# A change to a kernel

A Trainium2 kernel in Tile for eight cores. Each change is traced through the code before it is run; then its result is given, and at the end why.

## The inputs

The reference program's inputs, by name, type and shape, before any split over the cores:

~~~text
x: bfloat16 [4, 192, 128, 128]
L0_conv_w_qkv: bfloat16 [768, 192, 1, 1]
L0_conv_w_dw: bfloat16 [768, 1, 3, 3]
L0_conv_w_proj: bfloat16 [192, 192, 1, 1]
L0_conv_w_fc1: bfloat16 [12, 192, 1, 1]
L0_conv_b_fc1: bfloat16 [12]
L0_conv_w_fc2: bfloat16 [192, 12, 1, 1]
L0_conv_b_fc2: bfloat16 [192]
L0_conv_temperature: bfloat16 [8, 1, 1]
L1_conv_pos_w: bfloat16 [192, 1, 3, 3]
L1_conv_pos_b: bfloat16 [192]
L1_conv_qkv_w: bfloat16 [576, 192]
L1_conv_proj_w: bfloat16 [192, 192]
~~~

## The kernel

This version passes the check below. Parts that the changes do not touch are left out, as marked.

~~~python
import contextlib
import numpy as np
import concourse.bass as bass
import concourse.tile as tile
from concourse import mybir
from concourse.replica_groups import get_cc_xor_peer_info
BF = mybir.dt.bfloat16
F32 = mybir.dt.float32
ACTF = mybir.ActivationFunctionType
ALU = mybir.AluOpType
AX = mybir.AxisListType
PSUM = bass.MemoryType.PSUM
DRAM = bass.MemoryType.DRAM
GROUPS = [list(range(8))]
NPIX = 128 * 128
def input_shard_spec():
    return {"x": (("core_a", "core_b"), None, None, None)}
def _consts():
    ident = np.eye(128, dtype=np.float32)
    ones4 = np.zeros((128, 4), np.float32)
    for p in range(128):
        ones4[p, 2 * (p // 64) + (p % 64) // 32] = 1.0
# ... lines 23 to 35 left out
def kernel(tc, ins, outs):
    nc = tc.nc
    out = outs[0]
    mm = nc.tensor.matmul
    V, S, G, Q = nc.vector, nc.scalar, nc.gpsimd, nc.sync
# ... lines 41 to 48 left out
    es = contextlib.ExitStack()
    with es:
        cst = es.enter_context(tc.tile_pool(name="cst", bufs=1))
        ar = es.enter_context(tc.tile_pool(name="arena", bufs=1))
        dr = es.enter_context(tc.tile_pool(name="dr", bufs=1, space=DRAM))
        ppx = tc.tile_pool(name="pp", bufs=2)
        pp = ppx.__enter__()
        pm = es.enter_context(tc.tile_pool(name="pm", bufs=3, space=PSUM))
        def C(shape, dt, name):
            return cst.tile(shape, dt, name=name)
        def T(shape, dt, name):
            return pp.tile(shape, dt, name=name, bufs=1)
        x_sb = ar.tile([128, 3, 38, 128], BF, name="x_sb", offset=0)
        v_sb = ar.tile([128, 3, 36, 128], BF, name="v_sb", offset=29184)
        u_sb = ar.tile([128, 6, 33, 130], BF, name="u_sb", offset=57344)
        vp_sb = ar.tile([128, 3, 38, 130], BF, name="vp_sb", offset=108832)
        bdV = ar.tile([128, 3, 3, 128], BF, name="bdV", offset=138496)
        wqkT = ar.tile([128, 3, 384], BF, name="wqkT", offset=140800)
        dwW = ar.tile([128, 6, 6, 128], BF, name="dwW", offset=143104)
        wlT = ar.tile([128, 3, 192], BF, name="wlT", offset=152320)
        w_qkv = ins["L0_conv_w_qkv"].rearrange("o c a b -> o (c a b)")
        w_dw = ins["L0_conv_w_dw"].rearrange("o c a b -> o (c a b)")
        identf = C([128, 128], F32, "identf")
        ident = C([128, 128], BF, "ident")
        Q.dma_start(out=identf[:], in_=t_id[:, :])
        V.tensor_copy(ident[:], identf[:])
        nqk = T([64, 6, 192], BF, "nqk")
        wdwb = T([128, 6, 9], BF, "wdwb")
        cc = 0
        while cc < 192:
            n = min(48 - cc % 48, 64 - cc % 64)
            g, r = divmod(cc, 96)
            row = 48 * g + r if r < 48 else 192 + 48 * g + r - 48
            c, p = divmod(cc, 64)
            for e in range(2):
                Q.dma_start(out=nqk[p:p + n, c + 3 * e, :], in_=w_qkv[row + 96 * e:row + 96 * e + n, :])
            for e in range(2):
                for h in range(2):
                    S.dma_start(out=wdwb[64 * h + p:64 * h + p + n, c + 3 * e, :],
                                in_=w_dw[row + 96 * e:row + 96 * e + n, :])
            cc += n
        xin = ins["x"]
        mk = C([128, 2], F32, "mk")
        imk = C([128, 2], F32, "imk")
        def xload(h, i0, n, base, step):
            for k in range(3):
                a = xin[0, 64 * k:64 * k + 64, bass.ds(s * step + base, n), :]
                Q.dma_start(out=x_sb[64 * h:64 * h + 64, k, i0:i0 + n, :], in_=a)
# ... lines 97 to 99 left out
        Q.dma_start(out=mk[:], in_=t_msk[bass.ds(pid, 1), :].rearrange("a (p t) -> (a p) t", t=2))
# ... lines 101 to 109 left out
        ones4 = C([128, 4], BF, "ones4")
        Q.dma_start(out=ones4f[:], in_=t_ones4[:, :])
        V.tensor_copy(ones4[:], ones4f[:])
        def dupT(nat, o_part, permute=False):
            dup = pp.tile([128, 3, 2, 64], BF, name="dup", tag="dup", bufs=3)
            src = nat.rearrange("o (k i) -> o k i", k=3)
            if permute:
                for h in range(2):
                    for hd in range(2):
                        V.tensor_copy(
                            dup[:o_part, :, h, :].rearrange("o k (d e) -> o k d e", e=2)[:, :, :, hd],
                            src[:, :, 32 * hd:32 * hd + 32])
            else:
                V.tensor_copy(dup[:o_part], src.unsqueeze(2).broadcast_to([o_part, 3, 2, 64]))
            ps = pm.tile([128, 3, 128], BF, name="psT", tag="mm")
            for k in range(3):
                nc.tensor.transpose(ps[:, k, :o_part], dup[:o_part, k].rearrange("o a b -> o (a b)"),
                                    ident[:o_part, :o_part])
            return ps
        def dw_mats(dst, w, nch):
            for blk in range(2):
                for a in range(2):
# ... lines 132 to 148 left out
        def natload(src, name):
            t = pp.tile([64, 3, 192], BF, name=name, tag="nat", bufs=3)
            G.dma_start(out=t[:], in_=src.rearrange("(m o) c -> o m c", o=64))
            return t
        def build_bd(nat, bd, permute=False):
            G.memset(bd[:], 0.0)
            for m in range(3):
                ps = dupT(nat[:, m, :], 64, permute)
                S.copy(bd[0:64, :, m, 0:64], ps[0:64, :, 0:64])
                S.copy(bd[64:128, :, m, 64:128], ps[64:128, :, 0:64])
        def build_dup(nat, wd):
            for m in range(3):
                ps = dupT(nat[:, m, :], 64)
                S.copy(wd[:, :, 64 * m:64 * m + 64], ps[:, :, 0:64])
# ... lines 163 to 165 left out
        def dwload(src, name, eng):
            b = pp.tile([128, 3, 9], BF, name=name + "b", tag="dwb", bufs=2)
            f = C([128, 3, 9], F32, name)
            v = src.rearrange("(m o) t -> o m t", o=64)
            eng.dma_start(out=b[0:64], in_=v)
            eng.dma_start(out=b[64:128], in_=v)
            V.tensor_copy(f[:], b[:])
            return f
        wv_dw = dwload(w_dw[384:576, :], "wv_dw", S)
        pd = tc.tile_pool(name="pd", bufs=2, space=PSUM)
        pdp = pd.__enter__()
        pg = tc.tile_pool(name="pg", bufs=1, space=PSUM)
        pgp = pg.__enter__()
        gram = pgp.tile([96, 4, 96], F32, name="gram")
        def u_group(g):
            n = 4 if g < 4 else 1
            halves = (0, 1) if g < 4 else (1,)
            for c in range(6):
                ps = {h: pm.tile([128, 512], F32, name=f"psu{h}", tag="mm") for h in halves}
                for k in range(3):
                    for h in halves:
                        hs = slice(64 * h, 64 * h + 64)
                        j = 4 * g + 16 * h if g < 4 else 32
                        i0 = 2 * j + 4 if h == 0 else 2 * j - 32
                        for b in range(2):
                            mm(ps[h][64 * b:64 * b + 64, :n * 128], lhsT=wqkT[hs, k, 64 * c:64 * c + 64],
                               rhs=x_sb[hs, k, i0 + b:i0 + b + 2 * n - 1:2, :], start=(k == 0), stop=(k == 2))
                for h in halves:
                    j = 4 * g + 16 * h if g < 4 else 32
                    S.copy(u_sb[:, c, j:j + n, 1:129],
                           ps[h][:, :n * 128].rearrange("p (a b) -> p a b", b=128))
        def vp_group(p0, n):
            for m in range(3):
                ps = pm.tile([128, 512], F32, name="psv", tag="mm")
                for k in range(3):
                    mm(ps[:, :n * 128], lhsT=bdV[:, k, m, :], rhs=x_sb[:, k, p0:p0 + n, :],
                       start=(k == 0), stop=(k == 2))
                S.copy(vp_sb[:, m, p0:p0 + n, 1:129],
                       ps[:, :n * 128].rearrange("p (a b) -> p a b", b=128))
        nrow = [0]
        def dw_pair(j):
            qt = pp.tile([128, 2, 384], BF, name="qt", tag="qt", bufs=3)
            ps = pdp.tile([128, 8, 128], F32, name="psd", tag="psd")
            for c in range(6):
                for n in range(6):
                    blk, dx = divmod(n, 3)
                    mm(ps[:, c, :], lhsT=u_sb[:, c, j + blk, dx:dx + 128], rhs=dwW[:, c, n, :],
                       start=(n == 0), stop=(n == 5))
            S.copy(qt[:].rearrange("p b (c i) -> p c b i", c=6),
                   ps[:, 0:6, :].rearrange("p c (b i) -> p c b i", b=2))
            for b in range(2):
                for g in range(4):
                    a = qt[:, b, 96 * g:96 * g + 96]
                    mm(gram[:, g, :], lhsT=a, rhs=a, start=(nrow[0] == 0), stop=(nrow[0] == 255),
                       skip_group_check=True)
                    nrow[0] += 1
        def dw_v(m, r0, rows):
            d = v_sb[:, m, r0:r0 + rows, :]
            for n, t in enumerate((0, 1, 2, 3, 5, 6, 7, 8, 4)):
                dy, dx = divmod(t, 3)
                sv = vp_sb[:, m, r0 + dy:r0 + dy + rows, dx:dx + 128]
                if n == 0:
                    V.tensor_scalar(d, sv, wv_dw[:, m, t:t + 1], None, op0=ALU.mult)
                else:
                    tmp = ar.tile([128, 9, 128], BF, name="tmp", tag="tmp", bufs=3, offset=153472)
                    if n in (2, 5, 8):
                        S.activation(tmp[:, :rows], sv, ACTF.Copy, scale=wv_dw[:, m, t:t + 1])
                    else:
                        V.tensor_scalar(tmp[:, :rows], sv, wv_dw[:, m, t:t + 1], None, op0=ALU.mult)
                    V.tensor_tensor(d, d, tmp[:, :rows], op=ALU.add)
        vgroups = [(4 * j, 4) for j in range(9)] + [(36, 2)]
        u_group(0)
        vp_group(*vgroups[0])
        vp_group(*vgroups[1])
        vp_group(*vgroups[2])
        vn = 3
        for g in range(4):
            if g < 3:
                u_group(g + 1)
            else:
                u_group(4)
# ... lines 247 to 252 left out
            for n, j in enumerate(js):
                dw_pair(j)
                if n % 4 == 2 and vn < 10:
                    vp_group(*vgroups[vn])
                    vn += 1
            while vn < min(10, 3 + 3 * (g + 1)):
                vp_group(*vgroups[vn])
                vn += 1
            for m in range(3):
                dw_v(m, 9 * g, 9)
        RS = T([128, 3, 3, 38], F32, "RS")
        V.tensor_reduce(RS[:, :, 1, :], x_sb[:], axis=AX.X, op=ALU.add)
        V.tensor_tensor(RS[:, :, 0, :], RS[:, :, 1, :], x_sb[:, :, :, 127], op=ALU.subtract)
        V.tensor_tensor(RS[:, :, 2, :], RS[:, :, 1, :], x_sb[:, :, :, 0], op=ALU.subtract)
        TW = T([128, 3, 3, 3], F32, "TW")
        for dy in range(3):
            V.tensor_reduce(TW[0:64, :, dy, :], RS[0:64, :, :, 4 + dy:36 + dy], axis=AX.X, op=ALU.add)
            V.tensor_reduce(TW[64:128, :, dy, :], RS[64:128, :, :, dy:dy + 32], axis=AX.X, op=ALU.add)
        TWb = T([128, 3, 9], BF, "TWb")
        V.tensor_copy(TWb[:], TW[:].rearrange("p k a b -> p k (a b)"))
        nl = T([96, 2, 192], BF, "nl")
        G.dma_start(out=nl[:], in_=w_qkv[576:768, :].rearrange("(m o) c -> o m c", o=96))
        for m in range(2):
            ps = dupT(nl[:, m, :], 96)
            S.copy(wlT[:, :, 96 * m:96 * m + 96], ps[:, :, :96])
        wldb = T([96, 2, 9], BF, "wldb")
        G.dma_start(out=wldb[:], in_=w_dw[576:768, :].rearrange("(m o) t -> o m t", o=96))
        ex = T([96, 386], F32, "ex")
        psz = pm.tile([96, 2, 9], F32, name="psz", tag="mm")
# ... lines 282 to 289 left out
        every = ar.tile([96, 8, 386], F32, name="every", offset=57344)
        with tc.collective(replica_groups=GROUPS, shared_outs=[every[:]], sems=1) as cl:
            inc = cl.remote_dma_broadcast_einops(every[:], ex[:], remote_sem=cl.sems[0],
                                                 repeat="R p f -> S p R f")
            cl.wait_inc(cl.sems[0], inc, acquire=[every[:]])
        w1 = ins["L1_conv_qkv_w"]
        wpD = C([128, 3, 192], BF, "wpD")
        wPD = C([128, 3, 192], BF, "wPD")
        wqD = C([128, 3, 192], BF, "wqD")
        wkD = C([128, 3, 192], BF, "wkD")
        bdO = C([128, 3, 3, 128], BF, "bdO")
# ... lines 301 to 304 left out
        isel = ar.tile([96, 2, 3, 2, 64], F32, name="isel", offset=160384)
        G.dma_start(out=isel[:].rearrange("p a b c d -> p (a b c d)"), in_=t_isel[:, :])
        wpTd = T([96, 2, 3, 2, 64], BF, "wpTd")
        wpT48 = T([48, 4, 192], BF, "wpT48")
        ps = pm.tile([96, 2, 3, 64], BF, name="psp", tag="mm")
# ... lines 310 to 314 left out
        ps = pm.tile([48, 4, 3, 64], BF, name="psp2", tag="mm")
# ... lines 316 to 332 left out
        pb = C([128, 3], F32, "pb")
# ... lines 334 to 338 left out
        G.dma_start(out=nf1[:], in_=ins["L0_conv_w_fc1"].rearrange("o c a b -> o (c a b)"))
        nf2 = T([96, 2, 12], BF, "nf2")
        G.dma_start(out=nf2[:], in_=ins["L0_conv_w_fc2"].rearrange("(m o) c a b -> o m (c a b)", o=96))
        b1b = T([12, 1], BF, "b1b")
        G.dma_start(out=b1b[:], in_=ins["L0_conv_b_fc1"].rearrange("(o u) -> o u", u=1))
        b2b = T([96, 2], BF, "b2b")
        G.dma_start(out=b2b[:], in_=ins["L0_conv_b_fc2"].rearrange("(m o) -> o m", o=96))
# ... lines 346 to 349 left out
        ps = pm.tile([96, 2, 12], BF, name="psf", tag="mm")
# ... lines 351 to 353 left out
        ps = pm.tile([12, 2, 96], BF, name="psf2", tag="mm")
# ... lines 355 to 362 left out
        G.dma_start(out=hm[:], in_=t_hm[:, :])
        vpid = V.partition_id()
        b2 = (vpid // 2) * 2
        gs = T([96, 386], F32, "gs")
        V.tensor_tensor(gs[:], every[:, bass.ds(b2, 1), :].squeeze(1),
                        every[:, bass.ds(b2 + 1, 1), :].squeeze(1), op=ALU.add)
        G4 = gs[:, 0:384].rearrange("p (g c) -> p g c", g=4)
        dtmp = ar.tile([96, 4, 96], F32, name="dtmp", offset=163456)
# ... lines 371 to 376 left out
        S1 = ar.tile([96, 4, 96], F32, name="S1", offset=164992)
        V.tensor_tensor(S1[:], G4, rn[:].unsqueeze(2).broadcast_to([96, 4, 96]), op=ALU.mult)
        psS = pm.tile([96, 4, 96], F32, name="psS", tag="mm")
# ... lines 380 to 393 left out
        AB = ar.tile([48, 4, 192], BF, name="AB", offset=166528)
        AB2 = ar.tile([48, 4, 3, 2, 64], BF, name="AB2", offset=168064)
# ... lines 396 to 400 left out
        for m in range(3):
            psP = pm.tile([128, 192], F32, name="psP", tag="mm")
# ... lines 403 to 408 left out
        ps1 = pm.tile([12, 1], F32, name="ps1", tag="mm")
# ... lines 410 to 413 left out
        ps2 = pm.tile([96, 2], F32, name="ps2", tag="mm")
# ... lines 415 to 422 left out
        psc = pm.tile([128, 3], F32, name="psc", tag="mm")
# ... lines 424 to 427 left out
        ycst = C([128, 3], F32, "ycst")
        V.tensor_copy(ycst[:], psc[:])
        ppx.__exit__(None, None, None)
        pg.__exit__(None, None, None)
        pd.__exit__(None, None, None)
        y_sb = ar.tile([128, 3, 36, 130], BF, name="y_sb", offset=57344)
        z_sb = ar.tile([128, 3, 35, 128], BF, name="z_sb", offset=85504)
        G.memset(y_sb[:, :, :, 0:1], 0.0)
        G.memset(y_sb[:, :, :, 129:130], 0.0)
        def y_group(g):
            n = 4 if g < 4 else 2
            for m in range(3):
                ps = [pm.tile([128, 512], F32, name=f"psy{h}", tag="mm") for h in range(2)]
                for k in range(6):
                    for h in range(2):
                        hs = slice(64 * h, 64 * h + 64)
                        for b in range(2):
                            r = 8 * g + b
                            if k < 3:
                                mv = x_sb[hs, k, r + 1:r + 2 * n:2, :]
                            else:
                                mv = v_sb[hs, k - 3, r:r + 2 * n - 1:2, :]
                            wd = wpD if k < 3 else wPD
                            mm(ps[h][64 * b:64 * b + 64, :n * 128], lhsT=wd[hs, k % 3, 64 * m:64 * m + 64],
                               rhs=mv, start=(k == 0), stop=(k == 5))
                for h in range(2):
                    q0 = 18 * h + 4 * g
                    S.activation(y_sb[:, m, q0:q0 + n, 1:129],
                                 ps[h][:, :n * 128].rearrange("p (a b) -> p a b", b=128), ACTF.Identity,
                                 bias=ycst[:, m:m + 1])
        for g in (4, 0, 1, 2, 3):
# ... lines 459 to 463 left out
        def z_pairs(q0, n):
            for m in range(3):
                ps = pm.tile([128, 512], F32, name="psz", tag="mm")
                for e in range(6):
                    blk, dx = divmod(e, 3)
                    mm(ps[:, :n * 128], lhsT=zW[:, m, e, :], rhs=y_sb[:, m, q0 + blk:q0 + blk + n, dx:dx + 128],
                       start=(e == 0), stop=(e == 5))
                S.activation(z_sb[:, m, q0:q0 + n, :], ps[:, :n * 128].rearrange("p (a b) -> p a b", b=128),
                             ACTF.Identity, bias=pb[:, m:m + 1])
        def reflect(h, qd, qs_, e):
            hs = slice(64 * h, 64 * h + 64)
            zt2 = at.tile([128, 3, 128], BF, name="zt2", tag="zt2", bufs=1)
            V.tensor_scalar(zt2[hs], z_sb[hs, :, qs_, :], imk[hs, e:e + 1], None, op0=ALU.mult)
            V.scalar_tensor_tensor(z_sb[hs, :, qd, :], z_sb[hs, :, qd, :], mk[hs, e:e + 1], zt2[hs],
                                   op0=ALU.mult, op1=ALU.add)
        def z_stage(t):
            if t == 0:
                for q0, n in ((0, 4), (16, 4), (4, 3), (20, 3)):
                    z_pairs(q0, n)
                reflect(0, 1, 2, 0)
                reflect(0, 0, 3, 0)
                reflect(1, 0, 2, 0)
            else:
                z_pairs(3 + 4 * t, 4 if t < 3 else 1)
                z_pairs(19 + 4 * t, 4)
            if t == 3:
                reflect(1, 33, 32, 1)
                reflect(1, 34, 31, 1)
                reflect(0, 34, 32, 1)
        k_sb = ar.tile([128, 3, 38, 134], BF, name="k_sb", offset=0)
        vT0 = ar.tile([128, 3, 38, 2, 64], BF, name="vT0", offset=112384)
        vTs = [ar.tile([128, 2, 36, 2, 64], BF, name=f"vTs{b}", offset=o)
               for b, o in ((0, 30560), (1, 153856))]
        VOFF = (0, 10, 22)
        qs = [ar.tile([128, 3, 8, 128], BF, name=f"q{b}", offset=o) for b, o in ((0, 141568), (1, 147712))]
        psS_pool = es.enter_context(tc.tile_pool(name="psS", bufs=1, space=PSUM))
        psO_pool = es.enter_context(tc.tile_pool(name="psO", bufs=1, space=PSUM))
        at = es.enter_context(tc.tile_pool(name="at", bufs=1, reuse_waits="tile"))
        gath = [dr.tile([8, 128, 3 * 8 * 128], BF, name=f"gath{t}") for t in range(4)]
        def proj4(wd, m, evens, odds, n, dst_e, dst_o):
            pso = pm.tile([128, 512], F32, name="pso4", tag="mm")
            pse = pm.tile([128, 512], F32, name="pse4", tag="mm")
            for k in range(3):
                for ps, hh, qq in ((pso, 0, odds), (pse, 1, evens)):
                    hs = slice(64 * hh, 64 * hh + 64)
                    for h in range(2):
                        mm(ps[64 * h:64 * h + 64, :n * 128], lhsT=wd[hs, k, 64 * m:64 * m + 64],
                           rhs=z_sb[hs, k, qq[h]:qq[h] + n, :], start=(k == 0), stop=(k == 2))
            S.copy(dst_o, pso[:, :n * 128].rearrange("p (a b) -> p a b", b=128))
            S.copy(dst_e, pse[:, :n * 128].rearrange("p (a b) -> p a b", b=128))
        def stage_a(t):
            q_sb = qs[t % 2]
            vs = vTs[t % 2]
            for m in range(3):
                e0, o0 = 4 * t + 1, 4 * t + 2
                proj4(wqD, m, (e0, e0 + 16), (o0, o0 + 16), 4, q_sb[:, m, 0:8:2, :], q_sb[:, m, 1:8:2, :])
            k0 = 0 if t == 0 else 6 + 8 * t
            k1 = 14 + 8 * t
            l = k0
            while l < k1:
                n = min(4, (k1 - l) // 2)
                for m in range(3):
                    p = l // 2
                    proj4(wkD, m, (p, p + 16), (p, p + 16), n,
                          k_sb[:, m, l + 1:l + 2 * n:2, 3:131], k_sb[:, m, l:l + 2 * n - 1:2, 3:131])
                l += 2 * n
            for m in range(3):
                d = m + 1
                for e in range(1, d + 1):
                    G.tensor_copy(k_sb[:, m, k0:k1, 3 - e], k_sb[:, m, k0:k1, 3 + e])
                    G.tensor_copy(k_sb[:, m, k0:k1, 130 + e], k_sb[:, m, k0:k1, 130 - e])
            for l in range(k0, k1, 2):
                ps = [pm.tile([128, 2, 192], F32, name=f"psvT{hh}", tag="mm") for hh in range(2)]
                for h in range(2):
                    for k in range(3):
                        for hh in range(2):
                            hs = slice(64 * hh, 64 * hh + 64)
                            mm(ps[hh][:, h, :], lhsT=z_sb[hs, k, l // 2 + 16 * h, :], rhs=wv1T[hs, k, :],
                               start=(k == 0), stop=(k == 2))
                for hh in range(2):
                    S.copy(vT0[:, :, l + hh, :, :].rearrange("p m h c -> p h m c"),
                           ps[hh][:].rearrange("p h (m c) -> p h m c", m=3))
            b0 = 8 * t
            for m in range(3):
                d = m + 1
                nr = 8 + 2 * d
                src = vT0[:, m, b0 + 3 - d:b0 + 11 + d].rearrange("p r h c -> p (r h c)")
                for sg_ in range(2):
                    dst = vs[:, sg_, VOFF[m]:VOFF[m] + nr].rearrange("p r h c -> p (r h c)")
                    if sg_ == 0:
                        Q.dma_start(out=dst[d:128], in_=src[0:128 - d])
                        for e in range(d):
                            Q.dma_start(out=dst[e:e + 1], in_=src[d - e:d - e + 1])
                    else:
                        Q.dma_start(out=dst[0:128 - d], in_=src[d:128])
                        for e in range(d):
                            Q.dma_start(out=dst[127 - e:128 - e], in_=src[127 - d + e:128 - d + e])
        def stage_b(t):
            q_sb = qs[t % 2]
            vs = vTs[t % 2]
            b0 = 8 * t
            Sp = psS_pool.tile([128, 2, 512], F32, name="Sp", tag="Sp")
            for m in range(3):
                d = m + 1
                for tap in range(9):
                    ty, tx = tap // 3 - 1, tap % 3 - 1
                    pr = at.tile([128, 8, 128], BF, name="pr", tag="pr", bufs=3)
                    rr = 3 + b0 + ty * d
                    cc_ = 3 + tx * d
                    V.tensor_tensor(pr[:], q_sb[:, m], k_sb[:, m, rr:rr + 8, cc_:cc_ + 128], op=ALU.mult)
                    for i in range(8):
                        col = m * 144 + (i % 4) * 36 + tap
                        mm(Sp[:, i // 4, col:col + 28:9], lhsT=pr[:, i, :], rhs=ones4[:], start=True, stop=True)
            mxs = at.tile([128, 2, 48], F32, name="mxs", tag="mxs", bufs=1)
            e1 = ar.tile([128, 3, 32, 9], F32, name=f"e1_{t}", offset=52064)
            sms = at.tile([128, 96], F32, name="sms", tag="sms", bufs=1)
            en = ar.tile([128, 3, 9, 32], BF, name=f"en_{t}", offset=55520)
            Sv = Sp[:, :, 0:432].rearrange("p b (g t) -> p b g t", t=9)
            V.tensor_reduce(mxs[:], Sv, axis=AX.X, op=ALU.max)
            for b in range(2):
                V.tensor_tensor(e1[:, :, 16 * b:16 * b + 16, :],
                                Sv[:, b].rearrange("p (m g) t -> p m g t", m=3),
                                mxs[:, b, :].rearrange("p (m g) -> p m g", m=3).unsqueeze(3).broadcast_to([128, 3, 16, 9]),
                                op=ALU.subtract)
            S.activation(e1[:], e1[:], ACTF.Exp, scale=32.0 ** -0.5)
            V.tensor_reduce(sms[:], e1[:].rearrange("p m g t -> p (m g) t"), axis=AX.X, op=ALU.add)
            V.reciprocal(sms[:], sms[:])
            V.tensor_tensor(en[:].rearrange("p m t g -> p m g t"), e1[:],
                            sms[:].rearrange("p (m g) -> p m g", m=3).unsqueeze(3).broadcast_to([128, 3, 32, 9]),
                            op=ALU.mult)
            o_sb = at.tile([128, 3, 8, 128], BF, name="o_sb", tag="o_sb", bufs=1)
            for m in range(3):
                d = m + 1
                Op = psO_pool.tile([128, 8, 128], F32, name="Op", tag="Op")
                for tap in range(9):
                    ty, tx = tap // 3 - 1, tap % 3 - 1
                    if tx == 0:
                        r0 = b0 + 3 + ty * d
                        vv = vT0[:, m, r0:r0 + 8]
                    else:
                        r0 = VOFF[m] + d + ty * d
                        vv = vs[:, 0 if tx < 0 else 1, r0:r0 + 8]
                    pe = at.tile([128, 16, 32, 2], BF, name="pe", tag="pr2", bufs=3)
                    V.tensor_tensor(pe[:], vv.rearrange("p r h (d e) -> p (r h) d e", e=2),
                                    en[:, m, tap, :].rearrange("p (g e) -> p g e", e=2).unsqueeze(2).broadcast_to([128, 16, 32, 2]),
                                    op=ALU.mult)
                    for i in range(8):
                        mm(Op[:, i, :], lhsT=pe[:, 2 * i:2 * i + 2].rearrange("p h d e -> p (h d e)"),
                           rhs=ident[:], start=(tap == 0 and i % 4 == 0), stop=(tap == 8), skip_group_check=True)
                S.copy(o_sb[:, m], Op[:])
            ost = at.tile([128, 3, 8, 128], BF, name="ost", tag="ost", bufs=1)
            for a in range(2):
                for m in range(3):
                    ps = pm.tile([128, 512], F32, name="pso", tag="mm")
                    for k in range(3):
                        mm(ps[:], lhsT=bdO[:, k, m, :], rhs=o_sb[:, k, 4 * a:4 * a + 4, :],
                           start=(k == 0), stop=(k == 2))
                    pv = ps[:].rearrange("p (a b) -> p a b", b=128)
                    S.copy(ost[:, m, 4 * a:4 * a + 4, :], pv)
            send(t, ost)
        def store(t, src, c):
            b, sh = divmod(c, 2)
            for h in range(2):
                row = 64 * sh + 32 * h + 8 * t
                G.dma_start(
                    out=out[b, :, row:row + 8, :].rearrange("(m o) r c -> o m (r c)", o=64),
                    in_=src[64 * h:64 * h + 64, :].rearrange("o (m f) -> o m f", m=3))
        def send(t, ost):
            gt = gath[t]
            sem = cl.sems[t]
            mine = ost[:].rearrange("p m r c -> p (m r c)")
            for arm in tc.SwitchCoreId([mybir.EngineType.Pool], n=128):
                r = arm.logical % 8
                if r:
                    peer = get_cc_xor_peer_info(arm.logical, r, node_id_4=arm.node_id_4)
                    cl.remote_dma(gt[r], mine, remote_sem=sem, pid=peer.peer_pid, routing_id=peer.peer_routing_id,
                                  dma_engine_mask=peer.peer_dma_mask)
                else:
                    cl.wait_entry_barrier(synchronizes=[gt[:]])
                    store(t, mine, 0)
                    total = sum(get_cc_xor_peer_info(arm.logical + c, c, node_id_4=arm.node_id_4).peer_dma_mask.bit_count()
                                for c in range(1, 8))
                    cl.wait_inc(sem, total, acquire=[gt[:]])
                    for c in range(1, 8):
                        store(t, gt[c], c)
        with tc.collective(replica_groups=GROUPS, shared_outs=[g[:] for g in gath], sems=4) as cl:
            z_stage(0)
            stage_a(0)
            for t in range(4):
                if t < 3:
                    z_stage(t + 1)
                    stage_a(t + 1)
                stage_b(t)
~~~

## The check

Each version is built for the chip and then run in the instruction-level simulator with its race detector on. The run must end, and the outputs must be finite and agree with the reference within bounds. A version can fail by a data race, a semaphore race, a deadlock, NaN or inf, wrong values, a read of memory that it has not written, or a refusal by the build. The simulator fills memory that was never written with NaN and refuses most reads of bytes that still belong to an earlier tile. Tile gives a tile its slot at its first write; tiles of one tag take their slots in the order in which the code first writes them, while other ready work may be reordered; a deadlock over slots is found when the kernel is built. The race detector takes semaphore waits and drains, with what follows from them, as order. Queue order serves between TensorE's matmuls and transposes, except in the row-tile case below; on another engine it does not order a compute instruction's write after an earlier compute instruction's read, whatever the distance. It also counts as data races, when nothing orders them, two engines on one PSUM bank and 32-partition quadrant, reads included; two matmuls from different row tiles of one tiling mode into one bank and quadrant; and two Pool instructions in which different Q7 cores both read or both write the same 16 partitions, the cores being counted from each operand's start partition. A wait on an engine's compute instruction covers its earlier compute instructions. Most reads of SBUF or PSUM bytes last written under another tensor's name are refused, padding included.

## Change 1, to the kernel above

~~~diff
--- before.py
+++ after.py
@@ -53,7 +53,8 @@
         dr = es.enter_context(tc.tile_pool(name="dr", bufs=1, space=DRAM))
         ppx = tc.tile_pool(name="pp", bufs=2)
         pp = ppx.__enter__()
-        pm = es.enter_context(tc.tile_pool(name="pm", bufs=3, space=PSUM))
+        pmx = tc.tile_pool(name="pm", bufs=4, space=PSUM)
+        pm = pmx.__enter__()
         def C(shape, dt, name):
             return cst.tile(shape, dt, name=name)
         def T(shape, dt, name):
@@ -74,19 +75,9 @@
         V.tensor_copy(ident[:], identf[:])
         nqk = T([64, 6, 192], BF, "nqk")
         wdwb = T([128, 6, 9], BF, "wdwb")
-        cc = 0
-        while cc < 192:
-            n = min(48 - cc % 48, 64 - cc % 64)
-            g, r = divmod(cc, 96)
-            row = 48 * g + r if r < 48 else 192 + 48 * g + r - 48
-            c, p = divmod(cc, 64)
-            for e in range(2):
-                Q.dma_start(out=nqk[p:p + n, c + 3 * e, :], in_=w_qkv[row + 96 * e:row + 96 * e + n, :])
-            for e in range(2):
-                for h in range(2):
-                    S.dma_start(out=wdwb[64 * h + p:64 * h + p + n, c + 3 * e, :],
-                                in_=w_dw[row + 96 * e:row + 96 * e + n, :])
-            cc += n
+        for h in range(2):
+            S.dma_start(out=wdwb[64 * h:64 * h + 64], in_=w_dw[0:384, :].rearrange("(c o) t -> o c t", o=64))
+        Q.dma_start(out=nqk[:], in_=w_qkv[0:384, :].rearrange("(c o) i -> o c i", o=64))
         xin = ins["x"]
         mk = C([128, 2], F32, "mk")
         imk = C([128, 2], F32, "imk")
@@ -172,7 +163,7 @@
             V.tensor_copy(f[:], b[:])
             return f
         wv_dw = dwload(w_dw[384:576, :], "wv_dw", S)
-        pd = tc.tile_pool(name="pd", bufs=2, space=PSUM)
+        pd = tc.tile_pool(name="pd", bufs=3, space=PSUM)
         pdp = pd.__enter__()
         pg = tc.tile_pool(name="pg", bufs=1, space=PSUM)
         pgp = pg.__enter__()
@@ -205,14 +196,16 @@
         nrow = [0]
         def dw_pair(j):
             qt = pp.tile([128, 2, 384], BF, name="qt", tag="qt", bufs=3)
-            ps = pdp.tile([128, 8, 128], F32, name="psd", tag="psd")
-            for c in range(6):
-                for n in range(6):
-                    blk, dx = divmod(n, 3)
-                    mm(ps[:, c, :], lhsT=u_sb[:, c, j + blk, dx:dx + 128], rhs=dwW[:, c, n, :],
-                       start=(n == 0), stop=(n == 5))
-            S.copy(qt[:].rearrange("p b (c i) -> p c b i", c=6),
-                   ps[:, 0:6, :].rearrange("p c (b i) -> p c b i", b=2))
+            for e in range(2):
+                ps = pdp.tile([128, 2, 192], F32, name="psd", tag="psd")
+                for c in range(3):
+                    for n in range(6):
+                        blk, dx = divmod(n, 3)
+                        mm(ps[:, :, 64 * c:64 * c + 64], lhsT=u_sb[:, 3 * e + c, j + blk, dx:dx + 128],
+                           rhs=dwW[:, 3 * e + c, n, :].rearrange("p (b i) -> p b i", b=2),
+                           start=(n == 0), stop=(n == 5))
+                S.copy(qt[:].rearrange("p b (g t c) -> p (b g) t c", t=2, c=48)[:, :, e, :],
+                       ps[:].rearrange("p b (g c) -> p (b g) c", c=48))
             for b in range(2):
                 for g in range(4):
                     a = qt[:, b, 96 * g:96 * g + 96]
@@ -232,18 +225,45 @@
                         S.activation(tmp[:, :rows], sv, ACTF.Copy, scale=wv_dw[:, m, t:t + 1])
                     else:
                         V.tensor_scalar(tmp[:, :rows], sv, wv_dw[:, m, t:t + 1], None, op0=ALU.mult)
-                    V.tensor_tensor(d, d, tmp[:, :rows], op=ALU.add)
+                    last = V.tensor_tensor(d, d, tmp[:, :rows], op=ALU.add)
+            return last
+        def pooled():
+            RS = T([128, 3, 3, 38], F32, "RS")
+            for k in range(3):
+                for r0 in range(0, 38, 10):
+                    n = min(10, 38 - r0)
+                    p1 = ar.tile([128, 10, 64], F32, name="p1", tag="p1", bufs=1, offset=168064)
+                    p2 = ar.tile([128, 10, 32], F32, name="p2", tag="p2", bufs=1, offset=170624)
+                    xr = x_sb[:, k, r0:r0 + n, :]
+                    G.tensor_tensor(p1[:, :n], xr[:, :, 0:64], xr[:, :, 64:128], op=ALU.add)
+                    G.tensor_tensor(p2[:, :n], p1[:, :n, 0:32], p1[:, :n, 32:64], op=ALU.add)
+                    G.tensor_tensor(p1[:, :n, 0:16], p2[:, :n, 0:16], p2[:, :n, 16:32], op=ALU.add)
+                    V.tensor_reduce(RS[:, k, 1, r0:r0 + n], p1[:, :n, 0:16], axis=AX.X, op=ALU.add)
+            V.tensor_tensor(RS[:, :, 0, :], RS[:, :, 1, :], x_sb[:, :, :, 127], op=ALU.subtract)
+            V.tensor_tensor(RS[:, :, 2, :], RS[:, :, 1, :], x_sb[:, :, :, 0], op=ALU.subtract)
+            TW = T([128, 3, 3, 3], F32, "TW")
+            for dy in range(3):
+                V.tensor_reduce(TW[0:64, :, dy, :], RS[0:64, :, :, 4 + dy:36 + dy], axis=AX.X, op=ALU.add)
+                V.tensor_reduce(TW[64:128, :, dy, :], RS[64:128, :, :, dy:dy + 32], axis=AX.X, op=ALU.add)
+            TWb = T([128, 3, 9], BF, "TWb")
+            V.tensor_copy(TWb[:], TW[:].rearrange("p k a b -> p k (a b)"))
+            nl = T([96, 2, 192], BF, "nl")
+            G.dma_start(out=nl[:], in_=w_qkv[576:768, :].rearrange("(m o) c -> o m c", o=96))
+            for m in range(2):
+                ps = dupT(nl[:, m, :], 96)
+                S.copy(wlT[:, :, 96 * m:96 * m + 96], ps[:, :, :96])
+            wldb = T([96, 2, 9], BF, "wldb")
+            G.dma_start(out=wldb[:], in_=w_dw[576:768, :].rearrange("(m o) t -> o m t", o=96))
+            return TWb, wldb
         vgroups = [(4 * j, 4) for j in range(9)] + [(36, 2)]
         u_group(0)
-        vp_group(*vgroups[0])
-        vp_group(*vgroups[1])
-        vp_group(*vgroups[2])
+        for j in range(3):
+            vp_group(*vgroups[j])
         vn = 3
         for g in range(4):
-            if g < 3:
-                u_group(g + 1)
-            else:
-                u_group(4)
+            u_group(g + 1)
+            if g == 1:
+                TWb, wldb = pooled()
             if g == 0:
                 js = [0, 1, 2, 16, 17, 18]
             elif g < 3:
@@ -252,31 +272,12 @@
                 js = [11, 12, 13, 14, 15, 27, 28, 29, 30, 31]
             for n, j in enumerate(js):
                 dw_pair(j)
-                if n % 4 == 2 and vn < 10:
+                if n % 3 == 2 and vn < 8 and g < 3:
                     vp_group(*vgroups[vn])
                     vn += 1
-            while vn < min(10, 3 + 3 * (g + 1)):
-                vp_group(*vgroups[vn])
-                vn += 1
-            for m in range(3):
-                dw_v(m, 9 * g, 9)
-        RS = T([128, 3, 3, 38], F32, "RS")
-        V.tensor_reduce(RS[:, :, 1, :], x_sb[:], axis=AX.X, op=ALU.add)
-        V.tensor_tensor(RS[:, :, 0, :], RS[:, :, 1, :], x_sb[:, :, :, 127], op=ALU.subtract)
-        V.tensor_tensor(RS[:, :, 2, :], RS[:, :, 1, :], x_sb[:, :, :, 0], op=ALU.subtract)
-        TW = T([128, 3, 3, 3], F32, "TW")
-        for dy in range(3):
-            V.tensor_reduce(TW[0:64, :, dy, :], RS[0:64, :, :, 4 + dy:36 + dy], axis=AX.X, op=ALU.add)
-            V.tensor_reduce(TW[64:128, :, dy, :], RS[64:128, :, :, dy:dy + 32], axis=AX.X, op=ALU.add)
-        TWb = T([128, 3, 9], BF, "TWb")
-        V.tensor_copy(TWb[:], TW[:].rearrange("p k a b -> p k (a b)"))
-        nl = T([96, 2, 192], BF, "nl")
-        G.dma_start(out=nl[:], in_=w_qkv[576:768, :].rearrange("(m o) c -> o m c", o=96))
-        for m in range(2):
-            ps = dupT(nl[:, m, :], 96)
-            S.copy(wlT[:, :, 96 * m:96 * m + 96], ps[:, :, :96])
-        wldb = T([96, 2, 9], BF, "wldb")
-        G.dma_start(out=wldb[:], in_=w_dw[576:768, :].rearrange("(m o) t -> o m t", o=96))
+            if g < 3:
+                for m in range(3):
+                    dw_v(m, 9 * g, 9)
         ex = T([96, 386], F32, "ex")
         psz = pm.tile([96, 2, 9], F32, name="psz", tag="mm")
         for m in range(2):
@@ -292,6 +293,10 @@
             inc = cl.remote_dma_broadcast_einops(every[:], ex[:], remote_sem=cl.sems[0],
                                                  repeat="R p f -> S p R f")
             cl.wait_inc(cl.sems[0], inc, acquire=[every[:]])
+        while vn < 10:
+            vp_group(*vgroups[vn])
+            vn += 1
+        vlast = dw_v(0, 27, 9)
         w1 = ins["L1_conv_qkv_w"]
         wpD = C([128, 3, 192], BF, "wpD")
         wPD = C([128, 3, 192], BF, "wPD")
@@ -364,8 +369,11 @@
         vpid = V.partition_id()
         b2 = (vpid // 2) * 2
         gs = T([96, 386], F32, "gs")
-        V.tensor_tensor(gs[:], every[:, bass.ds(b2, 1), :].squeeze(1),
-                        every[:, bass.ds(b2 + 1, 1), :].squeeze(1), op=ALU.add)
+        gsi = V.tensor_tensor(gs[:], every[:, bass.ds(b2, 1), :].squeeze(1),
+                              every[:, bass.ds(b2 + 1, 1), :].squeeze(1), op=ALU.add)
+        tc.add_manual_dep(gsi.ins, vlast.ins.name,
+                          mybir.DependencyInfo(mybir.DependencyClass.NoSync, mybir.DependencyReason.DATA),
+                          reason="values first, while the exchange is in flight")
         G4 = gs[:, 0:384].rearrange("p (g c) -> p g c", g=4)
         dtmp = ar.tile([96, 4, 96], F32, name="dtmp", offset=163456)
         V.tensor_tensor(dtmp[:], G4, identf[:96, :96].unsqueeze(1).broadcast_to([96, 4, 96]), op=ALU.mult)
@@ -427,9 +435,13 @@
                    start=(j == 0), stop=(j == 1))
         ycst = C([128, 3], F32, "ycst")
         V.tensor_copy(ycst[:], psc[:])
+        for m in range(1, 3):
+            dw_v(m, 27, 9)
         ppx.__exit__(None, None, None)
         pg.__exit__(None, None, None)
         pd.__exit__(None, None, None)
+        pmx.__exit__(None, None, None)
+        pm = es.enter_context(tc.tile_pool(name="pm2", bufs=4, space=PSUM))
         y_sb = ar.tile([128, 3, 36, 130], BF, name="y_sb", offset=57344)
         z_sb = ar.tile([128, 3, 35, 128], BF, name="z_sb", offset=85504)
         G.memset(y_sb[:, :, :, 0:1], 0.0)
@@ -452,24 +464,29 @@
                                rhs=mv, start=(k == 0), stop=(k == 5))
                 for h in range(2):
                     q0 = 18 * h + 4 * g
-                    S.activation(y_sb[:, m, q0:q0 + n, 1:129],
-                                 ps[h][:, :n * 128].rearrange("p (a b) -> p a b", b=128), ACTF.Identity,
-                                 bias=ycst[:, m:m + 1])
-        for g in (4, 0, 1, 2, 3):
+                    d, sp = y_sb[:, m, q0:q0 + n, 1:129], ps[h][:, :n * 128].rearrange("p (a b) -> p a b", b=128)
+                    if h and g > 2:
+                        V.tensor_scalar(d, sp, ycst[:, m:m + 1], None, op0=ALU.add)
+                    else:
+                        S.activation(d, sp, ACTF.Identity, bias=ycst[:, m:m + 1])
+        def y_stage(g):
             y_group(g)
             if g == 4:
                 V.tensor_scalar(y_sb[:, :, 34:36, :], y_sb[:, :, 34:36, :], mk[:, 1:2], None, op0=ALU.mult)
             if g == 0:
                 V.tensor_scalar(y_sb[:, :, 0:2, :], y_sb[:, :, 0:2, :], mk[:, 0:1], None, op0=ALU.mult)
-        def z_pairs(q0, n):
+        def z_pairs(q0, n, dve=False):
             for m in range(3):
                 ps = pm.tile([128, 512], F32, name="psz", tag="mm")
                 for e in range(6):
                     blk, dx = divmod(e, 3)
                     mm(ps[:, :n * 128], lhsT=zW[:, m, e, :], rhs=y_sb[:, m, q0 + blk:q0 + blk + n, dx:dx + 128],
                        start=(e == 0), stop=(e == 5))
-                S.activation(z_sb[:, m, q0:q0 + n, :], ps[:, :n * 128].rearrange("p (a b) -> p a b", b=128),
-                             ACTF.Identity, bias=pb[:, m:m + 1])
+                d, sp = z_sb[:, m, q0:q0 + n, :], ps[:, :n * 128].rearrange("p (a b) -> p a b", b=128)
+                if dve:
+                    V.tensor_scalar(d, sp, pb[:, m:m + 1], None, op0=ALU.add)
+                else:
+                    S.activation(d, sp, ACTF.Identity, bias=pb[:, m:m + 1])
         def reflect(h, qd, qs_, e):
             hs = slice(64 * h, 64 * h + 64)
             zt2 = at.tile([128, 3, 128], BF, name="zt2", tag="zt2", bufs=1)
@@ -479,7 +496,7 @@
         def z_stage(t):
             if t == 0:
                 for q0, n in ((0, 4), (16, 4), (4, 3), (20, 3)):
-                    z_pairs(q0, n)
+                    z_pairs(q0, n, q0 >= 16)
                 reflect(0, 1, 2, 0)
                 reflect(0, 0, 3, 0)
                 reflect(1, 0, 2, 0)
@@ -496,11 +513,11 @@
                for b, o in ((0, 30560), (1, 153856))]
         VOFF = (0, 10, 22)
         qs = [ar.tile([128, 3, 8, 128], BF, name=f"q{b}", offset=o) for b, o in ((0, 141568), (1, 147712))]
-        psS_pool = es.enter_context(tc.tile_pool(name="psS", bufs=1, space=PSUM))
-        psO_pool = es.enter_context(tc.tile_pool(name="psO", bufs=1, space=PSUM))
+        psS_pool = es.enter_context(tc.tile_pool(name="psS", bufs=2, space=PSUM))
+        psO_pool = es.enter_context(tc.tile_pool(name="psO", bufs=2, space=PSUM))
         at = es.enter_context(tc.tile_pool(name="at", bufs=1, reuse_waits="tile"))
         gath = [dr.tile([8, 128, 3 * 8 * 128], BF, name=f"gath{t}") for t in range(4)]
-        def proj4(wd, m, evens, odds, n, dst_e, dst_o):
+        def proj4(wd, m, evens, odds, n, dst_e, dst_o, dve=False):
             pso = pm.tile([128, 512], F32, name="pso4", tag="mm")
             pse = pm.tile([128, 512], F32, name="pse4", tag="mm")
             for k in range(3):
@@ -509,14 +526,14 @@
                     for h in range(2):
                         mm(ps[64 * h:64 * h + 64, :n * 128], lhsT=wd[hs, k, 64 * m:64 * m + 64],
                            rhs=z_sb[hs, k, qq[h]:qq[h] + n, :], start=(k == 0), stop=(k == 2))
-            S.copy(dst_o, pso[:, :n * 128].rearrange("p (a b) -> p a b", b=128))
+            (V.tensor_copy if dve else S.copy)(dst_o, pso[:, :n * 128].rearrange("p (a b) -> p a b", b=128))
             S.copy(dst_e, pse[:, :n * 128].rearrange("p (a b) -> p a b", b=128))
         def stage_a(t):
             q_sb = qs[t % 2]
             vs = vTs[t % 2]
             for m in range(3):
                 e0, o0 = 4 * t + 1, 4 * t + 2
-                proj4(wqD, m, (e0, e0 + 16), (o0, o0 + 16), 4, q_sb[:, m, 0:8:2, :], q_sb[:, m, 1:8:2, :])
+                proj4(wqD, m, (e0, e0 + 16), (o0, o0 + 16), 4, q_sb[:, m, 0:8:2, :], q_sb[:, m, 1:8:2, :], t == 0)
             k0 = 0 if t == 0 else 6 + 8 * t
             k1 = 14 + 8 * t
             l = k0
@@ -525,7 +542,7 @@
                 for m in range(3):
                     p = l // 2
                     proj4(wkD, m, (p, p + 16), (p, p + 16), n,
-                          k_sb[:, m, l + 1:l + 2 * n:2, 3:131], k_sb[:, m, l:l + 2 * n - 1:2, 3:131])
+                          k_sb[:, m, l + 1:l + 2 * n:2, 3:131], k_sb[:, m, l:l + 2 * n - 1:2, 3:131], t == 0)
                 l += 2 * n
             for m in range(3):
                 d = m + 1
@@ -558,68 +575,68 @@
                         Q.dma_start(out=dst[0:128 - d], in_=src[d:128])
                         for e in range(d):
                             Q.dma_start(out=dst[127 - e:128 - e], in_=src[127 - d + e:128 - d + e])
-        def stage_b(t):
+        def scores(t, m):
             q_sb = qs[t % 2]
+            d = m + 1
+            Sp = psS_pool.tile([128, 512], F32, name="Sp", tag="Sp")
+            def tap_(tap):
+                ty, tx = tap // 3 - 1, tap % 3 - 1
+                pr = at.tile([128, 8, 128], BF, name="pr", tag="pr", bufs=8)
+                rr = 3 + 8 * t + ty * d
+                cc_ = 3 + tx * d
+                V.tensor_tensor(pr[:], q_sb[:, m], k_sb[:, m, rr:rr + 8, cc_:cc_ + 128], op=ALU.mult)
+                for i in range(8):
+                    col = i * 36 + tap
+                    mm(Sp[:, col:col + 28:9], lhsT=pr[:, i, :], rhs=ones4[:], start=True, stop=True)
+            return Sp, [lambda tap=tap: tap_(tap) for tap in range(9)]
+        def softmax1(Sp):
+            mxs = at.tile([128, 32], F32, name="mxs", tag="mxs", bufs=2)
+            e1 = ar.tile([128, 32, 9], F32, name="e1", tag="e1", bufs=2, offset=48992)
+            Sv = Sp[:, 0:288].rearrange("p (g t) -> p g t", t=9)
+            V.tensor_reduce(mxs[:], Sv, axis=AX.X, op=ALU.max)
+            V.tensor_tensor(e1[:], Sv, mxs[:].unsqueeze(2).broadcast_to([128, 32, 9]), op=ALU.subtract)
+            S.activation(e1[:], e1[:], ACTF.Exp, scale=32.0 ** -0.5)
+            return e1
+        def softmax2(e1):
+            sms = at.tile([128, 32], F32, name="sms", tag="sms", bufs=2)
+            en = ar.tile([128, 9, 32], BF, name="en", tag="en", bufs=2, offset=51296)
+            V.tensor_reduce(sms[:], e1[:], axis=AX.X, op=ALU.add)
+            V.reciprocal(sms[:], sms[:])
+            V.tensor_tensor(en[:].rearrange("p t g -> p g t"), e1[:],
+                            sms[:].unsqueeze(2).broadcast_to([128, 32, 9]), op=ALU.mult)
+            return en
+        def values(t, m, en, o_sb):
             vs = vTs[t % 2]
-            b0 = 8 * t
-            Sp = psS_pool.tile([128, 2, 512], F32, name="Sp", tag="Sp")
-            for m in range(3):
-                d = m + 1
-                for tap in range(9):
-                    ty, tx = tap // 3 - 1, tap % 3 - 1
-                    pr = at.tile([128, 8, 128], BF, name="pr", tag="pr", bufs=3)
-                    rr = 3 + b0 + ty * d
-                    cc_ = 3 + tx * d
-                    V.tensor_tensor(pr[:], q_sb[:, m], k_sb[:, m, rr:rr + 8, cc_:cc_ + 128], op=ALU.mult)
-                    for i in range(8):
-                        col = m * 144 + (i % 4) * 36 + tap
-                        mm(Sp[:, i // 4, col:col + 28:9], lhsT=pr[:, i, :], rhs=ones4[:], start=True, stop=True)
-            mxs = at.tile([128, 2, 48], F32, name="mxs", tag="mxs", bufs=1)
-            e1 = ar.tile([128, 3, 32, 9], F32, name=f"e1_{t}", offset=52064)
-            sms = at.tile([128, 96], F32, name="sms", tag="sms", bufs=1)
-            en = ar.tile([128, 3, 9, 32], BF, name=f"en_{t}", offset=55520)
-            Sv = Sp[:, :, 0:432].rearrange("p b (g t) -> p b g t", t=9)
-            V.tensor_reduce(mxs[:], Sv, axis=AX.X, op=ALU.max)
-            for b in range(2):
-                V.tensor_tensor(e1[:, :, 16 * b:16 * b + 16, :],
-                                Sv[:, b].rearrange("p (m g) t -> p m g t", m=3),
-                                mxs[:, b, :].rearrange("p (m g) -> p m g", m=3).unsqueeze(3).broadcast_to([128, 3, 16, 9]),
-                                op=ALU.subtract)
-            S.activation(e1[:], e1[:], ACTF.Exp, scale=32.0 ** -0.5)
-            V.tensor_reduce(sms[:], e1[:].rearrange("p m g t -> p (m g) t"), axis=AX.X, op=ALU.add)
-            V.reciprocal(sms[:], sms[:])
-            V.tensor_tensor(en[:].rearrange("p m t g -> p m g t"), e1[:],
-                            sms[:].rearrange("p (m g) -> p m g", m=3).unsqueeze(3).broadcast_to([128, 3, 32, 9]),
-                            op=ALU.mult)
-            o_sb = at.tile([128, 3, 8, 128], BF, name="o_sb", tag="o_sb", bufs=1)
-            for m in range(3):
-                d = m + 1
-                Op = psO_pool.tile([128, 8, 128], F32, name="Op", tag="Op")
-                for tap in range(9):
-                    ty, tx = tap // 3 - 1, tap % 3 - 1
-                    if tx == 0:
-                        r0 = b0 + 3 + ty * d
-                        vv = vT0[:, m, r0:r0 + 8]
-                    else:
-                        r0 = VOFF[m] + d + ty * d
-                        vv = vs[:, 0 if tx < 0 else 1, r0:r0 + 8]
-                    pe = at.tile([128, 16, 32, 2], BF, name="pe", tag="pr2", bufs=3)
-                    V.tensor_tensor(pe[:], vv.rearrange("p r h (d e) -> p (r h) d e", e=2),
-                                    en[:, m, tap, :].rearrange("p (g e) -> p g e", e=2).unsqueeze(2).broadcast_to([128, 16, 32, 2]),
-                                    op=ALU.mult)
-                    for i in range(8):
-                        mm(Op[:, i, :], lhsT=pe[:, 2 * i:2 * i + 2].rearrange("p h d e -> p (h d e)"),
-                           rhs=ident[:], start=(tap == 0 and i % 4 == 0), stop=(tap == 8), skip_group_check=True)
-                S.copy(o_sb[:, m], Op[:])
+            d = m + 1
+            Op = [psO_pool.tile([128, 4, 128], F32, name=f"Op{a}", tag="Op") for a in range(2)]
+            def tap_(tap):
+                ty, tx = tap // 3 - 1, tap % 3 - 1
+                if tx == 0:
+                    r0 = 8 * t + 3 + ty * d
+                    vv = vT0[:, m, r0:r0 + 8]
+                else:
+                    r0 = VOFF[m] + d + ty * d
+                    vv = vs[:, 0 if tx < 0 else 1, r0:r0 + 8]
+                pe = at.tile([128, 16, 32, 2], BF, name="pe", tag="pr", bufs=8)
+                V.tensor_tensor(pe[:], vv.rearrange("p r h (d e) -> p (r h) d e", e=2),
+                                en[:, tap, :].rearrange("p (g e) -> p g e", e=2).unsqueeze(2).broadcast_to([128, 16, 32, 2]),
+                                op=ALU.mult)
+                for i in range(8):
+                    mm(Op[i // 4][:, i % 4, :], lhsT=pe[:, 2 * i:2 * i + 2].rearrange("p h d e -> p (h d e)"),
+                       rhs=ident[:], start=(tap == 0 and i % 4 == 0), stop=(tap == 8), skip_group_check=True)
+                if tap == 8:
+                    for a in range(2):
+                        S.copy(o_sb[m][:, 4 * a:4 * a + 4, :], Op[a][:])
+            return [lambda tap=tap: tap_(tap) for tap in range(9)]
+        def outproj(t, o_sb):
             ost = at.tile([128, 3, 8, 128], BF, name="ost", tag="ost", bufs=1)
             for a in range(2):
                 for m in range(3):
                     ps = pm.tile([128, 512], F32, name="pso", tag="mm")
                     for k in range(3):
-                        mm(ps[:], lhsT=bdO[:, k, m, :], rhs=o_sb[:, k, 4 * a:4 * a + 4, :],
+                        mm(ps[:], lhsT=bdO[:, k, m, :], rhs=o_sb[k][:, 4 * a:4 * a + 4, :],
                            start=(k == 0), stop=(k == 2))
-                    pv = ps[:].rearrange("p (a b) -> p a b", b=128)
-                    S.copy(ost[:, m, 4 * a:4 * a + 4, :], pv)
+                    S.copy(ost[:, m, 4 * a:4 * a + 4, :], ps[:].rearrange("p (a b) -> p a b", b=128))
             send(t, ost)
         def store(t, src, c):
             b, sh = divmod(c, 2)
@@ -647,10 +664,43 @@
                     for c in range(1, 8):
                         store(t, gt[c], c)
         with tc.collective(replica_groups=GROUPS, shared_outs=[g[:] for g in gath], sems=4) as cl:
+            for g in (0, 1, 2, 4):
+                y_stage(g)
             z_stage(0)
+            y_stage(3)
             stage_a(0)
-            for t in range(4):
-                if t < 3:
+            Sp, cur = scores(0, 0)
+            for f in cur:
+                f()
+            e1 = softmax1(Sp)
+            for u in range(12):
+                t, m = divmod(u, 3)
+                if m == 0:
+                    o_sb = [ar.tile([128, 8, 128], BF, name=f"o_sb{k}", offset=52448 + 2048 * k) for k in range(2)]
+                    o_sb.append(at.tile([128, 8, 128], BF, name="o_sb2", tag="o_sb2", bufs=1))
+                nxt = []
+                if u < 11:
+                    Sp, nxt = scores(*divmod(u + 1, 3))
+                    nxt[0]()
+                    nxt[1]()
+                en = softmax2(e1)
+                vals = values(t, m, en, o_sb)
+                if u < 11:
+                    for sc, ev in ((2, 0), (3, 1), (4, 2), (5, None), (6, 3), (7, None), (8, 4)):
+                        nxt[sc]()
+                        if ev is not None:
+                            vals[ev]()
+                    vals[5]()
+                    vals[6]()
+                    e1 = softmax1(Sp)
+                    vals[7]()
+                    vals[8]()
+                else:
+                    for f in vals:
+                        f()
+                if m == 0 and t < 3:
                     z_stage(t + 1)
+                if m == 1 and t < 3:
                     stage_a(t + 1)
-                stage_b(t)
+                if m == 2:
+                    outproj(t, o_sb)
~~~

### Trace

1. Hunks in order.
 - `pm` becomes a hand-closed pool of 4 banks.
 - `nqk` and `wdwb` load in natural channel order.
 - `pd` becomes 3 buffers.
 - `dw_pair` uses two one-bank tiles.
 - `dw_v` returns its last instruction. `pooled()` takes the row sums, with arena tiles `p1` and `p2` on Pool.
 - The value loop is thinned; its last part moves behind the first collective, with a manual edge on `gs`.
 - `pm2` replaces `pm` before `y_sb`.
 - Some evacuations move to VectorE.
 - `psS` and `psO` get 2 buffers; attention is split by head group `m`; the driver is a 12-unit pipeline.

2. PSUM count. `psd` is [128, 2, 192] fp32, 1536 bytes, one bank. Early: pm 4 + pd 3 + gram 1 = 8. Late: pm2 4 + Sp 2 + Op 2 = 8, with `Sp` 2048 bytes and each `Op` 4·128·4 = 2048. The Trainium skill gives 8 banks, so both phases fit exactly. `pg`, `pd`, `pmx` close in reverse order of opening before `pm2` opens. The closures read the variable `pm`, so `proj4` and `y_group` get the new pool.

3. Channel order: does gram still see q and k of one head together? Formerly 48 q rows and 48 k rows alternated in the load. Now chunk c holds rows 64c..64c+63, so chunks 0-2 are q and 3-5 are k, in `nqk` and `wdwb` alike. The copy for e writes `(g t c)` with t = e: group g gets q at 96g..96g+47 and k at 96g+48..96g+95. The merge `(b g)` is uniform: strides 384 and 96 with four g, and 192 and 48 in `ps`. That is the old `qt` layout. `dw_mats` is left out, but its argument keeps its shape and its (b i) columns are used as before.

4. Accumulation in `ps[:, :, 64 * c:64 * c + 64]`: can c=1's start spoil c=0? First-matmul flags clear bits over the bank, not data, and c=0 has issued all six matmuls by then. Nothing adds to it later. Gram still counts 32·2·4 = 256, so `nrow[0] == 255` is the last.

5. Value rows. js has 6 entries for g=0 and 10 for g=3; the 32 pairs leave 16 for g=1 and g=2 (left out, unchanged). With g=0, n=2 and 5 raise vn to 5; `dw_v(m, 0, 9)` reads rows 0..10, and groups 0-2 alone give 0..11. With g=1 rows 9..19 are needed, and groups up to 4 were already written. With g=2 rows 18..28 are needed, hence group 7. If g=1 and g=2 have 8 each, vn is 7 after g=1 and 8 at n=2 of g=2; any split giving two and one triggers does the same. Then `while vn < 10` writes rows 32..37 before `dw_v(0, 27, 9)` reads 27..37. m=1 and 2 follow before the pools close, so all 36 rows of `v_sb` exist before `y_stage`.

6. Do the late value writes collide with `every`? It covers 57344 to 69696, over `u_sb`, whose last reader `dw_pair` is earlier. `vp_sb` begins at 108832; `tmp` ends at 153472 + 6912 = 160384, where `isel` begins. `dtmp`, `S1`, `AB` lie above. No overlap.

7. `p1` spans 168064..170624 and `p2` ends at 171904, below the arena's existing end 153856 + 18432 = 172288. Row blocks are 10, 10, 10, 8, so RS row 1 is filled for all 38. Folding 128→64→32→16 then reducing gives the same sum in fp32. Pool reads SBUF only, and every operand starts at partition 0, so each core keeps its own partitions. `p1` is one slot: its next write waits for VectorE's reduce by Tile's tracking. `AB2` later writes before its own reads.

8. The manual edge: could it make a cycle? It is recorded from `gsi` to `vlast`, both on VectorE; `gsi` comes later in code, and `vlast` needs nothing from `gs` or `every`. Reading the edge as "from follows to" matches its stated reason. No cycle appears.

9. `z_stage(0)` runs before `y_stage(3)`. y rows present after 0, 1, 2, 4: 0..11, 16..17, 18..29, 34..35. The z pairs read rows 0..4, 16..20, 4..7 and 20..23. None is from g=3 (12..15, 30..33). Masks for g=0 and 4 are applied in `y_stage`, before the reads. `y_stage(3)` reads `x_sb` and `v_sb`, which `k_sb` and `vTs0` overwrite only in `stage_a(0)`, after it in code; z_sb (85504..112384) does not touch them.

10. New VectorE evacuations read one PSUM tensor and an fp32 [128,1] scalar into bf16 SBUF, which is legal. Each tile is a whole bank with one reading engine, so ScalarE and VectorE do not meet in one.

11. Attention space. `vTs0` ends at 30560 + 18432 = 48992; `e1` 2·1152 ends at 51296; `en` 2·576 at 52448; two `o_sb` at 56544, below `y_sb` at 57344. In `at`: pr 16384, mxs and sms 512, o_sb2 2048, ost 6144, zt2 768, total 25856 against 26112 earlier.

12. Indexing. The last score column is 7·36 + 8 + 27 = 287, so `0:288` is fully written; group g = 4i + head, which agrees with `pe`'s (r h) and e. `Op[i // 4]` starts at i=0 and i=4 on tap 0, one clear per bank, and other columns overwrite on clear bits. The lambdas bind `tap=tap`, and other names belong to their own call.

13. Slot order. At unit u, `Sp(u+1)` is first written after `softmax1(u)` read `Sp(u)`; two Sp suffice. `Op(u+1)` follows the copies of `Op(u)`. Each `pr` or `pe` is consumed in its own tap, so code order always frees one of eight. `e1(u+1)` comes after `softmax2(u)`. The next `o_sb0` is first written after `outproj` read the last one.

14. Pipeline dependences. `scores(1, 0)` is traced at u=2, after `stage_a(1)` at u=1. Middle trip t=1: `stage_a(2)` at u=4 writes k and vT0 rows 22 up; `scores(1, 2)` and `values(1, 2)` reach at most 8+3+3+7 = 21. `stage_a(2)` writes qs[0] and vTs[0], whose t=0 readers were all traced by u=2. At u=11 nothing further is scheduled and all nine values run. `z_stage(1)` gives rows 7..10 and 23..26, which `stage_a(1)` needs.

15. Weighing. No step left a fault. The riskiest new access is the deferred read of `vp_sb` rows 27..37; `while vn < 10:` ahead of `vlast = dw_v(0, 27, 9)` closes it. Remaining doubt sits in exactly full PSUM across pool replacement and in the edge's direction. The forecast is that the version passes.

Verdict before the run: it passes the check (chance of passing: 83 in 100).

### Result

The version passed the check.

## Why change 1 passed

A near version deadlocked:

~~~text
concourse.bass_interp.DeadlockException: Deadlock detected!
Tile k_sb_3061 (needed by I-3587, InstTensorCopy from kernel.py::516) is waiting for a slot of tag 'offset=0 bytes=30560 bufs=1 align_bytes=32' of pool 'arena' (bufs=1); live tiles on the bytes of that tag's free slots: v_sb_116, x_sb_115.
Tile pso4_3605 (needed by I-3607, InstMatmult from kernel.py::514) is waiting for a slot of tag 'mm' of pool 'pm2' (bufs=4); all of that tag's slots are held by pse4_3574, pse4_3590, pso4_3573, pso4_3589.
If the tiles on a line above must be live at the same time, raise bufs= for their tag or give some of them another tag.
[cut]
~~~

From that version to this one (the hunks that bear on the fault; 10 others are left out):

~~~diff
--- before.py
+++ after.py
@@ -650,25 +665,38 @@
                         store(t, gt[c], c)
         with tc.collective(replica_groups=GROUPS, shared_outs=[g[:] for g in gath], sems=4) as cl:
-            for g in (4, 0, 1, 2):
+            for g in (0, 1, 2, 4):
                 y_stage(g)
             z_stage(0)
+            y_stage(3)
             stage_a(0)
             Sp, cur = scores(0, 0)
             for f in cur:
                 f()
-            y_stage(3)
+            e1 = softmax1(Sp)
             for u in range(12):
                 t, m = divmod(u, 3)
                 if m == 0:
-                    o_sb = at.tile([128, 3, 8, 128], BF, name="o_sb", tag="o_sb", bufs=1)
-                en = softmax(Sp)
-                vals = values(t, m, en, o_sb)
+                    o_sb = [ar.tile([128, 8, 128], BF, name=f"o_sb{k}", offset=52448 + 2048 * k) for k in range(2)]
+                    o_sb.append(at.tile([128, 8, 128], BF, name="o_sb2", tag="o_sb2", bufs=1))
                 nxt = []
                 if u < 11:
                     Sp, nxt = scores(*divmod(u + 1, 3))
-                for i in range(9):
-                    if nxt:
-                        nxt[i]()
-                    vals[i]()
+                    nxt[0]()
+                    nxt[1]()
+                en = softmax2(e1)
+                vals = values(t, m, en, o_sb)
+                if u < 11:
+                    for sc, ev in ((2, 0), (3, 1), (4, 2), (5, None), (6, 3), (7, None), (8, 4)):
+                        nxt[sc]()
+                        if ev is not None:
+                            vals[ev]()
+                    vals[5]()
+                    vals[6]()
+                    e1 = softmax1(Sp)
+                    vals[7]()
+                    vals[8]()
+                else:
+                    for f in vals:
+                        f()
                 if m == 0 and t < 3:
                     z_stage(t + 1)
~~~

The likeliest place to break was the handover of arena bytes from `x_sb` and `v_sb` to `k_sb`. `k_sb` covers 0..30560; `x_sb` ends at 29184, where `v_sb` begins. `y_group` reads both old tiles, so `k_sb` cannot get its slot until the last group has read them. This version traces `y_stage(3)` before `stage_a(0)`, so those readers take their "mm" slots first.

The near version called `stage_a(0)` and `scores(0, 0)` first and `y_stage(3)` afterwards. Its message has a `proj4` copy (I-3587, InstTensorCopy) waiting for `k_sb`, with `x_sb` and `v_sb` live, and another `pso4` waiting for "mm" of `pm2`, all four slots held by `pso4` and `pse4` tiles. Those can be freed only by copies into `k_sb`. The remaining readers, the matmuls of `y_stage(3)` (the message does not name them; the near version's driver lines put them after `stage_a(0)`), needed "mm" slots later in code order, behind the `proj4` tiles: a cycle. The rule is the stated one: tiles of one tag are first written in code order. The build finds the cycle, so no program reaches a chip. Only the driver hunk moves that reader; it alone being enough was not run.

The trace in hindsight. The forecast was right. Step 9 decided it: it placed the `k_sb` and `vTs0` writes after `y_stage(3)`. It used this for data order only; step 13 covered Sp, Op, pr, e1 and `o_sb0` but not "mm" against the `k_sb` slot, so the deadlock risk was closed only in part.

Step 10 is false where it says the new evacuations read "an fp32 [128,1] scalar": the `V.tensor_copy` in `proj4` takes no scalar.

Step 3 (`dw_mats`), step 5 (js for g=1 and 2) and step 7 (`AB2` writes) rested on left-out lines; step 8 guessed the edge's direction. The pass settles that the full PSUM builds and the edge makes no cycle.

To carry over. When a change reorders stages around an arena tile that replaces older ones, check that every reader of the old tiles takes its PSUM slots, in code order, before the tiles whose evacuation writes the new one.
